# A change to a kernel

A Trainium2 kernel in Tile. Each change is traced through the code before it is run; then its result is given, and at the end why.

## The inputs

From the reference program:

~~~python
kernel_name = 'mk_perceiver_d1_seqx_r4_7f30c4'
~~~

The reference program's inputs, by name, type and shape:

~~~text
x: float32 [16, 64, 256]
ctx_1024: float32 [16, 1024, 256]
L0_xattn_cos: float32 [1024, 32]
L0_xattn_sin: float32 [1024, 32]
L0_xattn_ln_lat_g: float32 [256]
L0_xattn_ln_lat_b: float32 [256]
L0_xattn_ln_ctx_g: float32 [256]
L0_xattn_ln_ctx_b: float32 [256]
L0_xattn_Wq: float32 [256, 1024]
L0_xattn_Wkv: float32 [256, 2048]
L0_xattn_Wo: float32 [1024, 256]
L0_xattn_bo: float32 [256]
L0_attn_Wqkv: float32 [768, 256]
L0_attn_bqkv: float32 [768]
L0_attn_Wout: float32 [256, 256]
L0_attn_bout: float32 [256]
L0_attn_proj: float32 [16, 16, 64]
L0_ffn_Wg: float32 [256, 8]
L0_ffn_W1: float32 [8, 256, 1024]
L0_ffn_b1: float32 [8, 1024]
L0_ffn_W2: float32 [8, 1024, 256]
L0_ffn_b2: float32 [8, 256]
~~~

## The kernel

This version passes the check below. Parts that the changes do not touch are left out, as marked.

~~~python
from contextlib import ExitStack
import concourse.bass as bass
import concourse.tile as tile
from concourse import mybir
from concourse.bass import ds
from concourse.masks import make_identity
F32 = mybir.dt.float32
F32R = mybir.dt.float32r
F16 = mybir.dt.float16
AF = mybir.ActivationFunctionType
U32 = mybir.dt.uint32
I32 = mybir.dt.int32
ALU = mybir.AluOpType
AX = mybir.AxisListType
P = 128
D = 256
S = 1024
NT = 64
H = 16
DFF = 1024
NE = 8
PAY = 258
WS = 64.0
EMAX = 59874.14171519782
EMIN = 1.670170079024566e-05
class Ker:
    def __init__(self, ctx, tc, a, nb):
        self.tc, self.nc, self.a, self.nb = tc, tc.nc, a, nb
        self.ng = nb // 2
        self.cp = ctx.enter_context(tc.tile_pool(name="cp", bufs=1))
        self.dr = ctx.enter_context(tc.tile_pool(name="dr", bufs=2, space=bass.MemoryType.DRAM))
        self.pp = ctx.enter_context(tc.tile_pool(name="pp", bufs=2, space=bass.MemoryType.PSUM))
        nc = self.nc
        self.ident = self.cp.tile([P, P], F32, name="ident")
        make_identity(nc, self.ident)
        self.mhalf = self.cp.tile([P, 8], F32, name="mhalf")
        nc.gpsimd.memset(self.mhalf, -0.5)
        self.ones1 = self.cp.tile([1, P], F32, name="ones1")
        nc.gpsimd.memset(self.ones1, 1.0)
        self.x = {}
    def split(self, hi, lo, src, scale=1.0):
        nc = self.nc
        h = hi.bitcast(F32) if hi.dtype == F32R else hi
        nc.scalar.activation(hi, src, AF.Copy, scale=scale)
        if scale == 1.0:
            nc.vector.tensor_tensor(lo, src, h, ALU.subtract)
        else:
            nc.vector.scalar_tensor_tensor(lo, src, scale, h, ALU.mult, ALU.subtract)
    def rsig(self, pool, mv, n, tag):
        nc = self.nc
        v = pool.tile([P, n], F32, name=f"rv{tag}", tag=f"rv{tag}")
        nc.vector.tensor_scalar(v, mv[:, :, 1], 1e-5, None, ALU.add)
        r = pool.tile([P, n], F32, name=f"rr{tag}", tag=f"rr{tag}")
        nc.gpsimd.tensor_tensor(r, v, self.mhalf[:, :n], ALU.pow)
        nb = pool.tile([P, n], F32, name=f"rn{tag}", tag=f"rn{tag}")
        nc.vector.scalar_tensor_tensor(nb, mv[:, :, 0], -1.0, r, ALU.mult, ALU.mult)
        return r, nb
    def lnorm(self, pool, x, tag):
        nc = self.nc
        st = pool.tile([P, 6], F32, name=f"st{tag}", tag=f"st{tag}")
        nc.vector.bn_stats(st, x)
        mv = pool.tile([P, 1, 2], F32, name=f"mv{tag}", tag=f"mv{tag}")
        nc.vector.bn_aggr(mv[:, 0], st)
        r, nb = self.rsig(pool, mv, 1, tag)
        y = pool.tile([P, D], F32, name=f"y{tag}", tag=f"y{tag}")
        nc.vector.tensor_scalar(y, x, r, nb, ALU.mult, ALU.add)
        return y
    def transpose256(self, y):
        t = self.pp.tile([P, 2, P], F32, name="tr", tag="m")
        for kt in range(2):
            self.nc.tensor.transpose(t[:, kt], y[:, kt * P:(kt + 1) * P], self.ident)
        return t
    def weights(self, wp):
        nc, a, tc = self.nc, self.a, self.tc
        self.ct = wp.tile([P, S], F32, name="ct")
        self.sn = wp.tile([P, S], F32, name="sn")
        self.wkh = wp.tile([P, 2, 1024], F16, name="wkh")
        self.wkl = wp.tile([P, 2, 1024], F16, name="wkl")
        self.wvh = wp.tile([P, 2, 1024], F16, name="wvh")
        self.wvl = wp.tile([P, 2, 1024], F16, name="wvl")
        self.woh = wp.tile([P, 8, D], F16, name="woh")
        self.wol = wp.tile([P, 8, D], F16, name="wol")
        self.wq = wp.tile([P, 2, 1024], F32, name="wq")
        self.wqkv = wp.tile([P, 2, 768], F32, name="wqkv")
        self.wout = wp.tile([P, 2, D], F32, name="wout")
        self.proj = wp.tile([P, 2, 4, P], F32, name="proj")
        self.cols = wp.tile([P, 16], F32, name="cols")
        self.bo = wp.tile([P, D], F32, name="bo")
        self.bv = wp.tile([P, D], F32, name="bv")
# ... lines 90 to 133 stand in the diff
        self.x[g] = x
        nc.sync.dma_start(x, self.a["x"][g * P:(g + 1) * P, :])
        y = self.lnorm(sp, x, "a")
        y = self.lnorm(sp, y, "a")
        nc.gpsimd.tensor_tensor(x, x, self.bo, ALU.add)
        t = self.transpose256(y)
        latT = sp.tile([P, 2, P], F32, name="latT", tag="tT", bufs=2)
        for kt in range(2):
            nc.vector.tensor_scalar(latT[:, kt], t[:, kt], self.cols[:, 4 + kt:5 + kt],
                                    self.cols[:, 6 + kt:7 + kt], ALU.mult, ALU.add)
        yield
        for hf in range(2):
            ps = pp.tile([P, 4, P], F32, name="qps", tag="m")
            for i in range(4):
                for kt in range(2):
                    nc.tensor.matmul(ps[:, i], self.wq[:, kt, (hf * 4 + i) * P:(hf * 4 + i + 1) * P],
                                     latT[:, kt], start=(kt == 0), stop=(kt == 1))
            for b2 in range(2):
                qt = sp.tile([P, 4, 2, NT], F32, name="qbd", tag="qbd", bufs=5)
                nc.vector.tensor_tensor(
                    qt,
                    ps[:, :, b2 * NT:(b2 + 1) * NT].unsqueeze(2).broadcast_to([P, 4, 2, NT]),
                    self.hmask.unsqueeze(1).unsqueeze(3).broadcast_to([P, 4, 2, NT]),
                    ALU.mult)
                self.q[(2 * g + b2, hf)] = qt
            yield
    def zprep(self, b):
        nc, sp, pp, a = self.nc, self.sp, self.pp, self.a
        src = a["ctx"][b].rearrange("(p t) d -> p t d", t=8)
        for j in range(4):
            if j % 2 == 0:
                zth = sp.tile([P, 2, 512], F16, name="zth", tag="zth", bufs=3)
                ztl = sp.tile([P, 2, 512], F16, name="ztl", tag="ztl", bufs=3)
                self.zt[(b, j // 2)] = (zth, ztl)
            c = sp.tile([P, 2, D], F32, name="c", tag="c", bufs=4)
            nc.sync.dma_start(c, src[:, 2 * j:2 * j + 2, :])
            st = sp.tile([P, 2, 6], F32, name="cst", tag="cst")
            mv = sp.tile([P, 2, 2], F32, name="cmv", tag="cmv")
            for i in range(2):
                nc.vector.bn_stats(st[:, i], c[:, i])
                nc.vector.bn_aggr(mv[:, i], st[:, i])
            r, nb = self.rsig(sp, mv, 2, "c")
            for i in range(2):
                nc.gpsimd.tensor_scalar(c[:, i], c[:, i], r[:, i:i + 1], nb[:, i:i + 1],
                                        ALU.mult, ALU.add)
            nc.gpsimd.memset(c[:, :, 0:1], 1.0)
            yield
            t = pp.tile([P, 2, 2, P], F32, name="ztp", tag="m")
            for kt in range(2):
                for i in range(2):
                    nc.tensor.transpose(t[:, kt, i], c[:, i, kt * P:(kt + 1) * P], self.ident)
            dst = slice(j % 2 * 2 * P, (j % 2 * 2 + 2) * P)
            tf = t.rearrange("p k i s -> p k (i s)")
            nc.scalar.activation(zth[:, :, dst], tf, AF.Copy)
            nc.vector.tensor_tensor(ztl[:, :, dst], tf, zth[:, :, dst], ALU.subtract)
            self.c[(b, j)] = c
            yield
    def zsplit(self, b):
        nc, sp = self.nc, self.sp
        for j in range(4):
            c = self.c.pop((b, j))
            zh = sp.tile([P, 2, D], F32R, name="zh", tag="zh", bufs=5)
            zl = sp.tile([P, 2, D], F32R, name="zl", tag="zl", bufs=5)
            nc.scalar.activation(zh, c, AF.Copy)
            nc.gpsimd.tensor_tensor(zl, c, zh.bitcast(F32), ALU.subtract)
            self.z[(b, j)] = (zh, zl)
            yield
    def akeys(self, u):
        nc, sp, pp = self.nc, self.sp, self.pp
        b, hf = divmod(u, 2)
        for sc in range(2):
            zth, ztl = self.zt[(b, sc)]
            cs = slice(sc * 512, (sc + 1) * 512)
            for mp in range(2):
                k1 = sp.tile([P, 2, 512], F32, name="k1", tag="k1", bufs=6)
                qq = sp.tile([P, 2, 512], F32, name="qq", tag="qq", bufs=2)
                self.k[(u, sc, mp)] = k1
                for mi in range(2):
                    m = hf * 4 + mp * 2 + mi
                    ms = slice(m * P, (m + 1) * P)
                    ps = pp.tile([P, 512], F32, name="kps", tag="k")
                    n = 0
                    for w, zs in ((self.wkh, (zth, ztl)), (self.wkl, (zth,))):
                        for kt in range(2):
                            for z in zs:
                                nc.tensor.matmul(ps, w[:, kt, ms], z[:, kt],
                                                 start=(n == 0), stop=(n == 5))
                                n += 1
                    nc.vector.tensor_tensor(k1[:, mi], ps, self.ct[:, cs], ALU.mult)
                    nc.vector.tensor_tensor(qq[:, mi], ps, self.sn[:, cs], ALU.mult)
                    if mi == 1:
                        nc.gpsimd.dma_start(k1[0:64], qq[64:128], accum_op=ALU.add)
                        nc.gpsimd.dma_start(k1[64:128], qq[0:64], accum_op=ALU.add)
                    yield
    def bscore(self, u, st):
        nc, sp, pp = self.nc, self.sp, self.pp
        b, hf = divmod(u, 2)
        q = self.q[(b, hf)]
        ps = pp.tile([P, 512], F32, name="sps", tag="s")
        for i in range(4):
            k1 = self.k[(u, st // 4, i // 2)]
            nc.tensor.matmul(ps[:, i * P:(i + 1) * P], k1[:, i % 2, (st % 4) * P:(st % 4 + 1) * P],
# ... lines 236 to 243 left out
    def cacc(self, u, st):
        nc, sp, pp = self.nc, self.sp, self.pp
# ... lines 246 to 256 left out
    def epi(self, u):
        nc, sp, pp = self.nc, self.sp, self.pp
        b, hf = divmod(u, 2)
        g, b2 = divmod(b, 2)
# ... lines 261 to 271 left out
        oh = sp.tile([P, 2, 512], F16, name="oh", tag="oh", bufs=1)
        ol = sp.tile([P, 2, 512], F16, name="ol", tag="ol", bufs=1)
        self.split(oh, ol, of)
        yield
        ps = pp.tile([P, 4, NT], F32, name="vps", tag="m")
        for i in range(4):
            n = 0
            for w, os_ in ((self.wvh, (oh, ol)), (self.wvl, (oh,))):
                for kt in range(2):
                    for o in os_:
                        for h2 in range(2):
                            hl = 2 * i + h2
                            hc = (hf * 8 + hl) * 64
                            nc.tensor.matmul(ps[h2 * 64:(h2 + 1) * 64, i], w[:, kt, hc:hc + 64],
                                             o[:, kt, hl * NT:(hl + 1) * NT],
                                             start=(n == 0), stop=(n == 5))
                        n += 1
        if (b2, hf) == (0, 0):
            self.ath = sp.tile([P, 8, P], F16, name="ath", tag="ath")
            self.atl = sp.tile([P, 8, P], F16, name="atl", tag="atl")
        dst = (slice(None), slice(hf * 4, hf * 4 + 4), slice(b2 * NT, (b2 + 1) * NT))
        self.split(self.ath[dst], self.atl[dst], ps, 1.0 / WS)
        yield
        if (b2, hf) == (1, 1):
            ps = pp.tile([P, D], F32, name="wops", tag="m")
            n = 0
            for i in range(8):
                for at, w in ((self.ath, self.woh), (self.ath, self.wol), (self.atl, self.woh)):
# ... lines 300 to 302 left out
            nc.vector.scalar_tensor_tensor(x, ps, 1.0 / WS, x, ALU.mult, ALU.add)
            yield
            self.lo.append(self.linattn(g))
    def linattn(self, g):
        nc, sp, pp = self.nc, self.sp, self.pp
        x = self.x[g]
        y = self.lnorm(sp, x, "a")
        nc.gpsimd.tensor_tensor(x, x, self.bout, ALU.add)
# ... lines 311 to 313 left out
        yield
        ps = pp.tile([P, 4, P], F32, name="qkps", tag="m")
        for m in range(4):
            for kt in range(2):
                nc.tensor.matmul(ps[:, m], self.wqkv[:, kt, m * P:(m + 1) * P], yT[:, kt],
                                 start=(kt == 0), stop=(kt == 1))
        qk = sp.tile([P, 4, P], F32, name="qk", tag="qk", bufs=1)
        for m in range(4):
            nc.vector.tensor_scalar(qk[:, m], ps[:, m], self.cols[:, 8 + m:9 + m], None, ALU.add)
        ps = pp.tile([P, D], F32, name="vvps", tag="m")
        for kt in range(2):
            nc.tensor.matmul(ps, yT[:, kt], self.wqkv[:, kt, 512:768], start=(kt == 0), stop=(kt == 1))
        va = sp.tile([P, H, 17], F32, name="va", tag="va", bufs=1)
        nc.vector.tensor_tensor(va[:, :, 0:16], ps.rearrange("p (h d) -> p h d", d=16),
                                self.bv.rearrange("p (h d) -> p h d", d=16), ALU.add)
        nc.gpsimd.memset(va[:, :, 16:17], 1.0)
        yield
        cps = pp.tile([P, H, 17], F32, name="cps", tag="m")
        for hg in range(2):
            f = []
            for w in range(2):
                ps = pp.tile([P, 4, P], F32, name="fps", tag="m")
                for i in range(4):
                    nc.tensor.matmul(ps[:, i], self.proj[:, hg, i], qk[:, 2 * w + hg], start=True, stop=True)
                ft = sp.tile([P, 4, P], F32, name="ft", tag="ft", bufs=2)
                nc.scalar.activation(ft, ps, AF.Relu)
                f.append(ft)
            yield
            for hq in range(2):
                ps = pp.tile([P, 4, P], F32, name="atps", tag="m")
                for i in range(4):
                    pr, r0 = i, hq * 64
                    nc.tensor.matmul(ps[:, i], f[1][r0:r0 + 64, pr], f[0][r0:r0 + 64, pr],
                                     start=True, stop=True)
                am = sp.tile([P, 4, P], F32, name="am", tag="am", bufs=1)
                nc.vector.tensor_tensor(am, ps, self.cmask.unsqueeze(1).broadcast_to([P, 4, P]), ALU.mult)
# ... lines 350 to 352 left out
                yield
        nr = sp.tile([P, H, 1], F32, name="nr", tag="nr", bufs=1)
        nc.vector.tensor_scalar(nr, cps[:, :, 16:17], 1e-6, None, ALU.add)
        nc.vector.reciprocal(nr, nr)
        co = sp.tile([P, H, 16], F32, name="co", tag="co", bufs=1)
        nc.vector.tensor_tensor(co, cps[:, :, 0:16], nr.broadcast_to([P, H, 16]), ALU.mult)
        t = self.transpose256(co.rearrange("p h d -> p (h d)"))
        cT = sp.tile([P, 2, P], F32, name="cT", tag="tT", bufs=2)
        nc.scalar.copy(cT, t)
        yield
        ps = pp.tile([P, D], F32, name="lops", tag="m")
        for kt in range(2):
            nc.tensor.matmul(ps, cT[:, kt], self.wout[:, kt], start=(kt == 0), stop=(kt == 1))
        nc.vector.tensor_tensor(x, ps, x, ALU.add)
        yield
        yield from self.gate(g)
    def attention(self):
        tc = self.tc
        nu = 2 * self.nb
        self.c, self.q, self.z, self.zt, self.k, self.p = {}, {}, {}, {}, {}, {}
        with tc.tile_pool(name="wp", bufs=1) as wp:
# ... lines 374 to 387 stand in the diff
                def step(q):
                    while q:
                        try:
                            next(q[0])
                            return True
                        except StopIteration:
                            q.pop(0)
                    return False
                for u in range(nu + 1):
                    b, hf = divmod(u, 2)
                    ak = self.akeys(u + 1) if u + 1 < nu else iter(())
                    zp = iter(())
                    if b + 1 < self.nb:
                        zp = self.zsplit(b + 1) if hf else self.zprep(b + 1)
                    if u % 4 == 1 and u // 4 + 1 < self.ng:
                        qp = self.qprep(u // 4 + 1)
                    for st in range(8):
                        if u < nu:
                            self.bscore(u, st)
                        next(zp, None)
                        next(ak, None)
                        cu, cst = divmod(u * 8 + st - LAG, 8)
                        if 0 <= cu < nu:
# ... lines 411 to 417 stand in the diff
                        if not step(hi) or st % 2:
                            step(self.lo)
                for _ in ws:
                    pass
                while step(hi) or step(self.lo):
                    pass
                self.table(sp)
# ... lines 425 to 460 stand in the diff
        pay = sp.tile([P, 2, PAY], F32, name="pay", tag="pay", bufs=1)
        y = self.lnorm(sp, x, "a")
        for j in range(2):
            nc.gpsimd.tensor_copy(pay[:, j, :D], y)
            nc.gpsimd.tensor_scalar(pay[:, j, D + 1:D + 2], self.tid, 1.0, float(g * P), ALU.mult, ALU.add)
        t = self.transpose256(y)
        yT = sp.tile([P, 2, P], F32, name="yT", tag="tT", bufs=2)
        nc.scalar.copy(yT, t)
        yield
        ps = pp.tile([P, NE], F32, name="gps", tag="m")
        for kt in range(2):
            nc.tensor.matmul(ps, yT[:, kt], self.wg[:, kt], start=(kt == 0), stop=(kt == 1))
        lg = sp.tile([P, NE], F32, name="lg", tag="lg")
        nc.vector.tensor_copy(lg, ps)
        m8 = sp.tile([P, 8], F32, name="m8", tag="m8")
        nc.vector.max(m8, lg)
        ix = sp.tile([P, 8], U32, name="ix", tag="ix")
        nc.vector.max_index(ix, m8, lg)
        df = sp.tile([P, 1], F32, name="df", tag="df")
        nc.vector.tensor_tensor(df, m8[:, 1:2], m8[:, 0:1], ALU.subtract)
# ... lines 481 to 483 left out
        nc.vector.tensor_scalar(w[:, 0:1], e, 1.0, None, ALU.add)
        nc.vector.reciprocal(w[:, 0:1], w[:, 0:1])
        nc.vector.tensor_tensor(w[:, 1:2], e, w[:, 0:1], ALU.mult)
        nc.vector.tensor_scalar(pay[:, :, D], w, 1.0 / WS, None, ALU.mult)
# ... lines 488 to 490 left out
        for j in range(2):
            nc.vector.tensor_scalar(m[:, j], self.io[:, 0], ixf[:, j:j + 1], None, ALU.is_equal)
        mm = sp.tile([P, NE], F32, name="mm", tag="mm")
        nc.vector.tensor_tensor(mm, m[:, 0], m[:, 1], ALU.add)
        yield
        ps = pp.tile([P, NE], F32, name="rps", tag="m")
        nc.tensor.matmul(ps, self.tri, mm, start=True, stop=False)
        nc.tensor.matmul(ps, self.ones, self.msum, start=False, stop=True)
        rk = sp.tile([P, 1, NE], F32, name="rk", tag="rk")
        nc.vector.tensor_tensor(rk[:, 0], ps, self.io[:, 1], ALU.add)
        rr = sp.tile([P, 2, NE], F32, name="rr_", tag="rr_")
        nc.vector.tensor_tensor(rr, m, rk.broadcast_to([P, 2, NE]), ALU.mult)
        sf = sp.tile([P, 2], F32, name="sf", tag="sf")
        nc.vector.tensor_reduce(sf, rr, AX.X, ALU.add)
        si = [sp.tile([P, 1], U32, name=f"si{j}", tag=f"si{j}") for j in range(2)]
        for j in range(2):
            nc.vector.tensor_copy(si[j], sf[:, j:j + 1])
        nc.vector.tensor_tensor(self.msum, self.msum, mm, ALU.add)
        for j in range(2):
            nc.gpsimd.indirect_dma_start(self.buf, bass.IndirectOffsetOnAxis(ap=si[j], axis=0),
                                         pay[:, j], None)
        gw = sp.tile([P, NE], F32, name="gw", tag="gw")
        nc.vector.tensor_scalar(gw, m[:, 0], w[:, 0:1], None, ALU.mult)
        nc.vector.scalar_tensor_tensor(gw, m[:, 1], w[:, 1:2], gw, ALU.mult, ALU.add)
        yield
        t = pp.tile([P, P], F32, name="gtr", tag="m")
        nc.tensor.transpose(t[:NE], gw, self.ident)
        gT = sp.tile([NE, P], F32, name="gT", tag="gT")
        nc.vector.tensor_copy(gT, t[:NE])
        ps = pp.tile([P, D], F32, name="b2ps", tag="m")
        nc.tensor.matmul(ps, gT, self.b2, start=True, stop=True)
        nc.vector.tensor_tensor(x, ps, x, ALU.add)
        nc.sync.dma_start(self.a["out"][g * P:(g + 1) * P, :], x)
# ... lines 524 to 529 stand in the diff
                if q < 4:
                    kt, c = divmod(q, 2)
                    src = a["w1"][e, kt * P:(kt + 1) * P, c * 512:(c + 1) * 512]
                    dst = wf
                else:
                    f = 2 * (q - 4)
                    src = a["w2"][e, f * P:(f + 2) * P, :].rearrange("(f p) d -> p f d", p=P)
                    dst = wf.rearrange("p (f d) -> p f d", f=2)
# ... lines 538 to 548 stand in the diff
        nc.vector.tensor_copy(c[:, :, 0], ps[0:1])
        k = self.tc_
        b = sp.tile([1, NE, NE], F32, name="tb", tag="tb", bufs=1)
        nc.vector.tensor_tensor(b, c.broadcast_to([1, NE, NE]),
                                k[:, 0:64].rearrange("p (e r) -> p e r", e=NE), ALU.is_gt)
        t = sp.tile([1, 1, NE], F32, name="tt", tag="tt", bufs=1)
        nc.vector.tensor_reduce(t[:, 0], b, AX.X, ALU.add)
        nc.vector.tensor_tensor(b, t.broadcast_to([1, NE, NE]),
# ... lines 557 to 632 stand in the diff
        k = Ker(ctx, tc, a, nb)
        k.moe_setup()
        k.attention()
        k.moe()
def _layout(**i):
    import numpy as np
    f = lambda n: np.ascontiguousarray(np.asarray(i[n], dtype=np.float32))
    x, ctx = f("x"), f("ctx_1024")
    nb = x.shape[0]
    r = {}
    r["x"] = x.reshape(nb * NT, D)
    r["ctx"] = ctx
    for n in ("cos", "sin"):
        t = f("L0_xattn_" + n)
        t = t.reshape(P, 8, 32).transpose(2, 1, 0).reshape(32, S)
        r[n] = np.tile(t, (4, 1))
    perm = np.array([(2 * m + h2) * 64 + hf * 32 + j
                     for m in range(8) for hf in range(2) for h2 in range(2) for j in range(32)])
    wkv = f("L0_xattn_Wkv")
    r["wk"] = wkv[:, :1024][:, perm]
    r["wv"] = wkv[:, 1024:]
    r["wq"] = f("L0_xattn_Wq")[:, perm]
    r["wo"] = f("L0_xattn_Wo")
    r["bo"] = f("L0_xattn_bo")
    r["wqkv"] = f("L0_attn_Wqkv").T
    r["wout"] = f("L0_attn_Wout").T
    bq = f("L0_attn_bqkv")
    r["bv"] = bq[512:]
    r["bout"] = f("L0_attn_bout")
    pr = f("L0_attn_proj")
    pj = np.zeros((P, 2, 4, P), np.float32)
    for h in range(H):
        hl = h % 8
        pj[hl * 16:(hl + 1) * 16, h // 8, hl // 2, (hl % 2) * 64:(hl % 2 + 1) * 64] = pr[h]
    r["proj"] = pj
    col = lambda v: v.reshape(-1, P).T
    cg = f("L0_xattn_ln_ctx_g")
    r["gc0"] = cg[0:1]
    r["cols"] = np.concatenate(
        [col(cg), col(f("L0_xattn_ln_ctx_b")), col(f("L0_xattn_ln_lat_g")),
         col(f("L0_xattn_ln_lat_b")), col(bq[:512]), np.zeros((P, 4), np.float32)], axis=1)
    hm = np.zeros((P, 2), np.float32)
    for p in range(P):
        hm[p, (p // 32) % 2] = 0.125
# ... lines 677 to 689 stand in the diff
    r["w2"] = f("L0_ffn_W2")
    r["b1"] = f("L0_ffn_b1").reshape(NE, 8, P).transpose(0, 2, 1)
    r["b2"] = f("L0_ffn_b2")
    return {k: np.ascontiguousarray(v) for k, v in r.items()}
def kernel(**inputs):
    import numpy as np
    import concourse.bacc as bacc
    from concourse.bass_utils import run_bass_kernel_spmd as run
    nb = inputs["x"].shape[0]
    nc = bacc.Bacc("TRN2", target_bir_lowering=False, num_devices=1)
    arrays, args = {}, {}
    for name, v in _layout(**inputs).items():
        arrays[f"in_{name}_dram"] = v
        args[name] = nc.dram_tensor(f"in_{name}_dram", v.shape, mybir.dt.from_np(v.dtype),
                                    kind="ExternalInput").ap()
    args["out"] = nc.dram_tensor("out_0_dram", (nb * NT + P, D), F32, kind="ExternalOutput").ap()
# ... lines 706 to 708 left out
    return np.asarray(r.results[0]["out_0_dram"])[:nb * NT].reshape(nb, NT, D)
~~~

## The check

Each version is built for the chip and then run in the instruction-level simulator with its race detector on. The run must end, and the outputs must be finite and agree with the reference within bounds. A version can fail by a data race, a semaphore race, a deadlock, NaN or inf, wrong values, a read of memory that it has not written, or a refusal by the build. The simulator fills memory that was never written with NaN and refuses most reads of bytes that still belong to an earlier tile. Tile gives a tile its slot at its first write; tiles of one tag take their slots in the order in which the code first writes them, while other ready work may be reordered; a deadlock over slots is found when the kernel is built.

## Change 1, to the kernel above

~~~diff
--- before.py
+++ after.py
@@ -90,44 +90,61 @@
         self.bout = wp.tile([P, D], F32, name="bout")
         self.hmask = wp.tile([P, 2], F32, name="hmask")
         self.cmask = wp.tile([P, P], F32, name="cmask")
-        with tc.tile_pool(name="wtmp", bufs=2) as tp:
-            nc.scalar.dma_start(self.cols, a["cols"])
-            nc.sync.dma_start(self.hmask, a["hmask"])
-            for ap, row in ((self.bo, "bo"), (self.bv, "bv"), (self.bout, "bout")):
-                nc.scalar.dma_start(ap, a[row].partition_broadcast(P))
-            nc.sync.dma_start(self.ct, a["cos"])
-            nc.sync.dma_start(self.sn, a["sin"])
-            nc.vector.tensor_scalar(self.ct, self.ct, 1.0 / WS, None, ALU.mult)
-            nc.vector.tensor_scalar(self.sn[0:64], self.sn[0:64], 1.0 / WS, None, ALU.mult)
-            nc.vector.tensor_scalar(self.sn[64:128], self.sn[64:128], -1.0 / WS, None, ALU.mult)
-            nc.sync.dma_start(self.wq, a["wq"].rearrange("(k p) n -> p k n", p=P))
-            g0 = tp.tile([P, 1], F32, name="g0", tag="g0")
-            nc.scalar.dma_start(g0, a["gc0"].partition_broadcast(P))
-            for src, hi, lo in (("wk", self.wkh, self.wkl), ("wv", self.wvh, self.wvl)):
-                w = tp.tile([P, 2, 1024], F32, name="w", tag="w")
-                nc.sync.dma_start(w, a[src].rearrange("(k p) n -> p k n", p=P))
-                r0 = tp.tile([P, 1024], F32, name="r0", tag="r0")
-                nc.scalar.dma_start(r0, a[src][0:1, :].squeeze(0).partition_broadcast(P))
-                nc.vector.tensor_scalar(r0, r0, g0, None, ALU.mult)
-                w2 = tp.tile([P, 2, 1024], F32, name="w2", tag="w2")
-                for kt in range(2):
-                    nc.vector.scalar_tensor_tensor(
-                        w2[:, kt], w[:, kt], self.cols[:, kt:kt + 1], r0, ALU.mult, ALU.subtract)
-                for half in range(2):
-                    ps = self.pp.tile([P, 512], F32, name="bw", tag="m")
-                    for kt in range(2):
-                        nc.tensor.matmul(ps[0:1], self.cols[:, 2 + kt:3 + kt],
-                                         w[:, kt, half * 512:(half + 1) * 512],
-                                         start=(kt == 0), stop=(kt == 1))
-                    nc.vector.tensor_copy(w2[0:1, 0, half * 512:(half + 1) * 512], ps[0:1])
-                self.split(hi, lo, w2, WS)
-            w = tp.tile([P, 8, D], F32, name="wo_", tag="w")
-            nc.sync.dma_start(w, a["wo"].rearrange("(k p) n -> p k n", p=P))
-            self.split(self.woh, self.wol, w, WS)
-            nc.sync.dma_start(self.wqkv, a["wqkv"].rearrange("(k p) n -> p k n", p=P))
-            nc.sync.dma_start(self.wout, a["wout"].rearrange("(k p) n -> p k n", p=P))
-            nc.sync.dma_start(self.proj, a["proj"])
-            nc.sync.dma_start(self.cmask, a["cmask"])
+        nc.scalar.dma_start(self.cols, a["cols"])
+        self.g0 = wp.tile([P, 1], F32, name="g0")
+        nc.scalar.dma_start(self.g0, a["gc0"].partition_broadcast(P))
+    def kv_weights(self, src, hi, lo, c):
+        nc, sp, a = self.nc, self.sp, self.a
+        cs = slice(c * 512, (c + 1) * 512)
+        w = sp.tile([P, 2, 512], F32, name="w", tag="k1", bufs=6)
+        nc.sync.dma_start(w, a[src][:, cs].rearrange("(k p) n -> p k n", p=P))
+        r0 = sp.tile([P, 512], F32, name="r0", tag="p", bufs=2)
+        nc.scalar.dma_start(r0, a[src][0:1, cs].squeeze(0).partition_broadcast(P))
+        nc.vector.tensor_scalar(r0, r0, self.g0, None, ALU.mult)
+        w2 = sp.tile([P, 2, 512], F32, name="w2", tag="qq", bufs=2)
+        for kt in range(2):
+            nc.vector.scalar_tensor_tensor(
+                w2[:, kt], w[:, kt], self.cols[:, kt:kt + 1], r0, ALU.mult, ALU.subtract)
+        ps = self.pp.tile([P, 512], F32, name="bw", tag="m")
+        for kt in range(2):
+            nc.tensor.matmul(ps[0:1], self.cols[:, 2 + kt:3 + kt], w[:, kt],
+                             start=(kt == 0), stop=(kt == 1))
+        nc.vector.tensor_copy(w2[0:1, 0], ps[0:1])
+        self.split(hi[:, :, cs], lo[:, :, cs], w2, WS)
+    def tables(self):
+        nc, a = self.nc, self.a
+        nc.scalar.dma_start(self.ct, a["cos"])
+        nc.scalar.dma_start(self.sn, a["sin"])
+        nc.vector.tensor_scalar(self.ct, self.ct, 1.0 / WS, None, ALU.mult)
+        nc.vector.tensor_scalar(self.sn[0:64], self.sn[0:64], 1.0 / WS, None, ALU.mult)
+        nc.vector.tensor_scalar(self.sn[64:128], self.sn[64:128], -1.0 / WS, None, ALU.mult)
+    def q_weights(self):
+        nc, a = self.nc, self.a
+        nc.scalar.dma_start(self.hmask, a["hmask"])
+        nc.scalar.dma_start(self.bo, a["bo"].partition_broadcast(P))
+        for hf in range(2):
+            nc.scalar.dma_start(self.wq[:, :, hf * 512:(hf + 1) * 512],
+                                a["wq"][:, hf * 512:(hf + 1) * 512].rearrange("(k p) n -> p k n", p=P))
+    def late_weights(self):
+        nc, sp, a = self.nc, self.sp, self.a
+        for c in range(2):
+            self.kv_weights("wv", self.wvh, self.wvl, c)
+            yield
+        for c in range(2):
+            w = sp.tile([P, 4, D], F32, name="wo_", tag="k1", bufs=6)
+            cs = slice(c * 4, c * 4 + 4)
+            nc.sync.dma_start(w, a["wo"][c * 512:(c + 1) * 512].rearrange("(k p) n -> p k n", p=P))
+            self.split(self.woh[:, cs], self.wol[:, cs], w, WS)
+            yield
+        for ap, row in ((self.bv, "bv"), (self.bout, "bout")):
+            nc.sync.dma_start(ap, a[row].partition_broadcast(P))
+        nc.sync.dma_start(self.wqkv, a["wqkv"].rearrange("(k p) n -> p k n", p=P))
+        nc.sync.dma_start(self.wout, a["wout"].rearrange("(k p) n -> p k n", p=P))
+        yield
+        nc.sync.dma_start(self.proj, a["proj"])
+        nc.sync.dma_start(self.cmask, a["cmask"])
+        self.moe_consts()
+        yield
     def qprep(self, g):
         nc, sp, pp = self.nc, self.sp, self.pp
         x = sp.tile([P, D], F32, name="x", tag="x", bufs=3)
@@ -374,14 +391,25 @@
             self.weights(wp)
             with tc.tile_pool(name="sp", bufs=2) as sp:
                 self.sp = sp
-                for _ in self.zprep(0):
-                    pass
-                for _ in self.zsplit(0):
+                self.kv_weights("wk", self.wkh, self.wkl, 0)
+                zp = self.zprep(0)
+                for _ in range(4):
+                    next(zp)
+                self.tables()
+                ak = self.akeys(0)
+                for _ in range(2):
+                    next(ak)
+                self.q_weights()
+                for _ in zp:
                     pass
                 for _ in self.qprep(0):
                     pass
-                for _ in self.akeys(0):
+                for _ in ak:
                     pass
+                self.kv_weights("wk", self.wkh, self.wkl, 1)
+                for _ in self.zsplit(0):
+                    pass
+                lw, bi = self.late_weights(), self.bufinit()
                 hi, self.lo, qp = [], [], iter(())
                 ws = self.wsplit()
                 LAG = 2
@@ -411,7 +439,9 @@
                             self.cacc(cu, cst)
                             if cst == 7:
                                 hi.append(self.epi(cu))
-                        if st % 4 == 2:
+                        if u == 0:
+                            next(lw, None)
+                        elif next(bi, 0) == next(bi, 0) == 0 and st % 3 == 1:
                             next(ws, None)
                         if st % 2 == 1:
                             next(qp, None)
@@ -425,36 +455,40 @@
     def moe_setup(self):
         nc, a, cp = self.nc, self.a, self.cp
         n = self.ng * P
-        self.R = n
-        self.ntile = 2 * self.ng + NE - 1
+        self.R = max(n, 2 * P)
+        self.nx = max(2 * self.ng - 4, 8)
         dr1 = self.dr
         self.buf = dr1.tile([NE * self.R + P, PAY], F32, name="buf", bufs=1)
-        self.wd = dr1.tile([NE, P, 8192], F16, name="wd", bufs=1)
+        self.wd = dr1.tile([NE, P, 4096 + 8], F32, name="wd", bufs=1)
         self.wg = cp.tile([P, 2, NE], F32, name="wg")
-        nc.scalar.dma_start(self.wg, a["wg"].rearrange("(k p) n -> p k n", p=P))
         self.b2 = cp.tile([NE, D], F32, name="b2")
-        nc.scalar.dma_start(self.b2, a["b2"])
         self.io = cp.tile([P, 2, NE], F32, name="io")
-        nc.scalar.dma_start(self.io, a["iota"].partition_broadcast(P))
         self.tri = cp.tile([P, P], F32, name="tri")
-        nc.scalar.dma_start(self.tri, a["tri"])
         self.ones = cp.tile([P, P], F32, name="ones")
+        self.tid = cp.tile([P, 1], F32, name="tid")
+        self.msum = cp.tile([P, NE], F32, name="msum")
+        self.tc_ = cp.tile([1, 128 + NE * (self.nx + 1)], F32, name="tc_")
         nc.gpsimd.memset(self.ones, 1.0)
-        self.tid = cp.tile([P, 1], F32, name="tid")
-        nc.scalar.dma_start(self.tid, a["tid"])
-        self.msum = cp.tile([P, NE], F32, name="msum")
         nc.gpsimd.memset(self.msum, 0.0)
-        self.tc_ = cp.tile([1, 128 + NE * self.ntile], F32, name="tc_")
-        nc.scalar.dma_start(self.tc_, a["tabc"])
-        with self.tc.tile_pool(name="zp", bufs=1) as zp:
-            z = zp.tile([P, 4, PAY], F32, name="zrow")
-            nc.gpsimd.memset(z, 0.0)
-            nc.gpsimd.tensor_scalar(z[:, :, D + 1:D + 2], z[:, :, D + 1:D + 2], self.tid, float(n),
-                                    ALU.add, ALU.add)
-            for r in range(0, NE * self.R, 4 * P):
-                nc.sync.dma_start(self.buf[r:r + 4 * P].rearrange("(t p) d -> p t d", p=P), z)
-            nc.sync.dma_start(self.buf[NE * self.R:], z[:, 0])
-            nc.sync.dma_start(a["out"][n:n + P, :], z[:, 0, :D])
+    def moe_consts(self):
+        nc, a = self.nc, self.a
+        nc.sync.dma_start(self.wg, a["wg"].rearrange("(k p) n -> p k n", p=P))
+        nc.sync.dma_start(self.b2, a["b2"])
+        nc.sync.dma_start(self.io, a["iota"].partition_broadcast(P))
+        nc.sync.dma_start(self.tri, a["tri"])
+        nc.sync.dma_start(self.tc_, a["tabc"])
+    def bufinit(self):
+        nc, a, n = self.nc, self.a, self.ng * P
+        nc.sync.dma_start(self.tid, a["tid"])
+        z = self.sp.tile([P, 2, PAY], F32, name="zrow", tag="pay", bufs=1)
+        nc.gpsimd.memset(z, 0.0)
+        nc.gpsimd.tensor_scalar(z[:, :, D + 1:D + 2], self.tid.unsqueeze(1).broadcast_to([P, 2, 1]),
+                                1.0, float(n), ALU.mult, ALU.add)
+        nc.sync.dma_start(a["out"][n:n + P, :], z[:, 0, :D])
+        for r in range(0, NE * self.R + P, 2 * P):
+            m = min(2, (NE * self.R + P - r) // P)
+            nc.sync.dma_start(self.buf[r:r + m * P].rearrange("(t p) d -> p t d", p=P), z[:, :m])
+            yield
     def gate(self, g):
         nc, sp, pp = self.nc, self.sp, self.pp
         x = self.x.pop(g)
@@ -524,6 +558,9 @@
         yield
     def wsplit(self):
         nc, sp, a = self.nc, self.sp, self.a
+        b1 = sp.tile([P, NE, 8], F32, name="b1s", tag="b1s", bufs=1)
+        nc.sync.dma_start(b1, a["b1"].rearrange("e p f -> p e f"))
+        nc.sync.dma_start(self.wd[:, :, 4096:].rearrange("e p f -> p e f"), b1)
         for e in range(NE):
             for q in range(8):
                 wf = sp.tile([P, 512], F32, name="wf", tag="wf", bufs=2)
@@ -538,11 +575,12 @@
                 nc.sync.dma_start(dst, src)
                 wo = sp.tile([P, 2, 512], F16, name="wo2", tag="wo2", bufs=2)
                 self.split(wo[:, 0], wo[:, 1], wf, WS)
-                nc.sync.dma_start(self.wd[e, :, q * 1024:(q + 1) * 1024],
-                                  wo.rearrange("p h n -> p (h n)"))
+                nc.sync.dma_start(self.wd[e, :, q * 512:(q + 1) * 512],
+                                  wo.rearrange("p h n -> p (h n)").bitcast(F32))
                 yield
     def table(self, sp):
-        nc, pp, NTL = self.nc, self.pp, self.ntile
+        nc, pp, nx = self.nc, self.pp, self.nx
+        n1 = nx + 1
         ps = pp.tile([P, NE], F32, name="nps", tag="m")
         nc.tensor.matmul(ps, self.ones, self.msum, start=True, stop=True)
         c = sp.tile([1, NE, 1], F32, name="tcn", tag="tcn", bufs=1)
@@ -557,76 +595,97 @@
                                 k[:, 64:128].rearrange("p (e r) -> p e r", e=NE), ALU.mult)
         ce = sp.tile([1, 1, NE], F32, name="ce", tag="ce", bufs=1)
         nc.vector.tensor_reduce(ce[:, 0], b, AX.X, ALU.add)
-        d = sp.tile([1, NTL, NE], F32, name="td", tag="td", bufs=1)
+        d = sp.tile([1, n1, NE], F32, name="td", tag="td", bufs=1)
         ki = k[:, 128:].rearrange("p (i e) -> p i e", e=NE)
-        nc.vector.tensor_tensor(d, ce.broadcast_to([1, NTL, NE]), ki, ALU.is_le)
-        ei = sp.tile([1, NTL], F32, name="ei", tag="ei", bufs=1)
+        nc.vector.tensor_tensor(d, ce.broadcast_to([1, n1, NE]), ki, ALU.is_le)
+        ei = sp.tile([1, n1], F32, name="ei", tag="ei", bufs=1)
         nc.vector.tensor_reduce(ei, d, AX.X, ALU.add)
-        nc.vector.tensor_tensor(d, d, t.broadcast_to([1, NTL, NE]), ALU.mult)
-        st = sp.tile([1, NTL], F32, name="st_", tag="st_", bufs=1)
+        nc.vector.tensor_tensor(d, d, t.broadcast_to([1, n1, NE]), ALU.mult)
+        st = sp.tile([1, n1], F32, name="st_", tag="st_", bufs=1)
         nc.vector.tensor_reduce(st, d, AX.X, ALU.add)
-        ri = sp.tile([1, NTL], F32, name="ri", tag="ri", bufs=1)
+        ri = sp.tile([1, n1], F32, name="ri", tag="ri", bufs=1)
         nc.vector.tensor_tensor(ri, ki[:, :, 0], st, ALU.subtract)
-        nc.vector.tensor_scalar(ri, ri, float(P), None, ALU.mult)
+        nc.vector.tensor_scalar(ri, ri, float(P), float(2 * P), ALU.mult, ALU.add)
         nc.vector.scalar_tensor_tensor(ri, ei, float(self.R), ri, ALU.mult, ALU.add)
         nc.vector.tensor_scalar(ri, ri, float(NE * self.R), None, ALU.min)
+        self.tab = self.cp.tile([1, 2, n1], I32, name="tab")
+        nc.vector.tensor_copy(ri[:, nx:], ce[:, 0, NE - 1:])
         nc.vector.tensor_scalar(ei, ei, float(NE - 1), None, ALU.min)
-        self.tab = self.cp.tile([1, 2, NTL], I32, name="tab")
         nc.vector.tensor_copy(self.tab[:, 0], ei)
         nc.vector.tensor_copy(self.tab[:, 1], ri)
+    def expert_load(self, e, row, nt):
+        nc, mp = self.nc, self.mp
+        wt = mp.tile([P, 4096 + 8], F32, name="wt", tag="wt", bufs=4)
+        nc.sync.dma_start(wt, self.wd[ds(e, 1)].rearrange("o p n -> (o p) n"))
+        xg = mp.tile([P, nt, PAY], F32, name="xg", tag="xg", bufs=4)
+        nc.scalar.dma_start(xg, self.buf[ds(row, nt * P), :].rearrange("(t p) d -> p t d", p=P))
+        return wt, xg
+    def expert(self, wt, xg, nt):
+        nc, pp, mp, a = self.nc, self.pp, self.mp, self.a
+        N = nt * P
+        b1 = wt[:, 4096:]
+        wt = wt[:, :4096].bitcast(F16).rearrange("p (q h n) -> p q h n", q=8, h=2)
+        ti = mp.tile([P, nt, 1], U32, name="ti", tag="ti", bufs=4)
+        nc.vector.tensor_copy(ti, xg[:, :, D + 1:D + 2])
+        t = pp.tile([P, 2, nt, P], F32, name="xtr", tag="m")
+        for kt in range(2):
+            for i in range(nt):
+                nc.tensor.transpose(t[:, kt, i], xg[:, i, kt * P:(kt + 1) * P], self.ident)
+        xh = mp.tile([P, 2, N], F16, name="xh", tag="xh", bufs=3)
+        xl = mp.tile([P, 2, N], F16, name="xl", tag="xl", bufs=3)
+        self.split(xh, xl, t.rearrange("p k i n -> p k (i n)"))
+        nf = 4 // nt
+        hh = mp.tile([P, 8, N], F16, name="hh", tag="hh", bufs=2)
+        hl = mp.tile([P, 8, N], F16, name="hl", tag="hl", bufs=2)
+        for c in range(8 // nf):
+            ps = pp.tile([P, nf, N], F32, name="hps", tag="k")
+            for fi in range(nf):
+                f = c * nf + fi
+                n = 0
+                for h, xs in ((0, (xh, xl)), (1, (xh,))):
+                    for kt in range(2):
+                        for xx in xs:
+                            nc.tensor.matmul(
+                                ps[:, fi], wt[:, kt * 2 + f // 4, h, f % 4 * P:(f % 4 + 1) * P],
+                                xx[:, kt], start=(n == 0), stop=(n == 5))
+                            n += 1
+            hf = mp.tile([P, nf, N], F32, name="hf", tag="hf", bufs=3)
+            for fi in range(nf):
+                f = c * nf + fi
+                nc.scalar.activation(hf[:, fi], ps[:, fi], AF.Relu, bias=b1[:, f:f + 1], scale=1.0 / WS)
+            fs = slice(c * nf, (c + 1) * nf)
+            self.split(hh[:, fs], hl[:, fs], hf)
+        for i in range(nt):
+            ts_ = slice(i * P, (i + 1) * P)
+            ps = pp.tile([P, D], F32, name="eps", tag="s")
+            n = 0
+            for f in range(8):
+                fs = slice(f % 2 * D, (f % 2 + 1) * D)
+                for ht, h in ((hh, 0), (hh, 1), (hl, 0)):
+                    nc.tensor.matmul(ps, ht[:, f, ts_], wt[:, 4 + f // 2, h, fs],
+                                     start=(n == 0), stop=(n == 23))
+                    n += 1
+            y = mp.tile([P, D], F32, name="y", tag="y", bufs=4)
+            nc.vector.tensor_scalar(y, ps, xg[:, i, D:D + 1], None, ALU.mult)
+            nc.gpsimd.indirect_dma_start(a["out"], bass.IndirectOffsetOnAxis(ap=ti[:, i], axis=0),
+                                         y, None, compute_op=ALU.add)
     def moe(self):
-        nc, tc, a, pp = self.nc, self.tc, self.a, self.pp
+        nc, tc = self.nc, self.tc
+        n1 = min(6, self.nx)
+        def regs(i):
+            return (nc.sync.value_load(self.tab[0:1, 0, i:i + 1], min_val=0, max_val=NE - 1),
+                    nc.scalar.value_load(self.tab[0:1, 1, i:i + 1], min_val=0, max_val=NE * self.R))
         with tc.tile_pool(name="mp", bufs=2) as mp:
-            for i in range(self.ntile):
-                ev = nc.sync.value_load(self.tab[0:1, 0, i:i + 1], min_val=0, max_val=NE - 1)
-                rv = nc.sync.value_load(self.tab[0:1, 1, i:i + 1], min_val=0, max_val=NE * self.R)
-                xg = mp.tile([P, PAY], F32, name="xg", tag="xg", bufs=4)
-                nc.sync.dma_start(xg, self.buf[ds(rv, P), :])
-                b1 = mp.tile([P, 8], F32, name="b1", tag="b1", bufs=4)
-                nc.sync.dma_start(b1, a["b1"][ds(ev, 1)].rearrange("o p f -> (o p) f"))
-                wt = mp.tile([P, 8, 2, 512], F16, name="wt", tag="wt", bufs=4)
-                wsrc = self.wd[ds(ev, 1)].rearrange("o p (q h n) -> (o p) q h n", q=8, h=2)
-                for hf in range(2):
-                    nc.sync.dma_start(wt[:, hf * 4:hf * 4 + 4], wsrc[:, hf * 4:hf * 4 + 4])
-                ti = mp.tile([P, 1], U32, name="ti", tag="ti", bufs=4)
-                nc.vector.tensor_copy(ti, xg[:, D + 1:D + 2])
-                t = self.transpose256(xg[:, :D])
-                xh = mp.tile([P, 2, P], F16, name="xh", tag="xh")
-                xl = mp.tile([P, 2, P], F16, name="xl", tag="xl")
-                self.split(xh, xl, t)
-                hh, hl = [], []
-                for c in range(2):
-                    ps = pp.tile([P, 4, P], F32, name="hps", tag="k")
-                    for f in range(4):
-                        n = 0
-                        for h, xs in ((0, (xh, xl)), (1, (xh,))):
-                            for kt in range(2):
-                                for xx in xs:
-                                    nc.tensor.matmul(ps[:, f], wt[:, kt * 2 + c, h, f * P:(f + 1) * P],
-                                                     xx[:, kt], start=(n == 0), stop=(n == 5))
-                                    n += 1
-                    hf = mp.tile([P, 4, P], F32, name="hf", tag="hf")
-                    for f in range(4):
-                        nc.scalar.activation(hf[:, f], ps[:, f], AF.Relu,
-                                             bias=b1[:, c * 4 + f:c * 4 + f + 1], scale=1.0 / WS)
-                    h_ = mp.tile([P, 4, P], F16, name="hh", tag="hh", bufs=4)
-                    l_ = mp.tile([P, 4, P], F16, name="hl", tag="hl", bufs=4)
-                    self.split(h_, l_, hf)
-                    hh.append(h_)
-                    hl.append(l_)
-                ps = pp.tile([P, D], F32, name="eps", tag="s")
-                n = 0
-                for f in range(8):
-                    w = wt[:, 4 + f // 2]
-                    fs = slice(f % 2 * D, (f % 2 + 1) * D)
-                    for ht, h in ((hh, 0), (hh, 1), (hl, 0)):
-                        nc.tensor.matmul(ps, ht[f // 4][:, f % 4], w[:, h, fs],
-                                         start=(n == 0), stop=(n == 23))
-                        n += 1
-                y = mp.tile([P, D], F32, name="y", tag="y", bufs=3)
-                nc.vector.tensor_scalar(y, ps, xg[:, D:D + 1], None, ALU.mult)
-                nc.gpsimd.indirect_dma_start(a["out"], bass.IndirectOffsetOnAxis(ap=ti, axis=0),
-                                             y, None, compute_op=ALU.add)
+            self.mp = mp
+            for e in range(NE):
+                self.expert(*self.expert_load(e, e * self.R, 2), 2)
+            for i in range(n1):
+                self.expert(*self.expert_load(*regs(i), 1), 1)
+            if self.nx > n1:
+                m = nc.values_load(self.tab[0:1, 1, self.nx:self.nx + 1], min_val=0, max_val=self.nx)
+                with tc.If(m > n1):
+                    for i in range(n1, self.nx):
+                        self.expert(*self.expert_load(*regs(i), 1), 1)
 def perceiver_kernel(tc, a):
     nb = a["ctx"].shape[0]
     with ExitStack() as ctx:
@@ -677,13 +736,15 @@
     r["hmask"] = hm
     s, t = np.meshgrid(np.arange(P), np.arange(P), indexing="ij")
     r["cmask"] = ((s <= t) & (s // NT == t // NT)).astype(np.float32)
-    n, ntile = nb * NT, nb + NE - 1
+    n = nb * NT
+    nx = max(nb - 4, 8)
     e8 = np.arange(NE)
-    r["iota"] = np.stack([e8, e8 * n]).astype(np.float32)
+    r["iota"] = np.stack([e8, e8 * max(n, 2 * P)]).astype(np.float32)
     r["tri"] = (s < t).astype(np.float32)
     r["tid"] = np.arange(P, dtype=np.float32)[:, None]
     r["tabc"] = np.concatenate(
-        [np.tile(e8 * P, NE), (e8[None, :] <= e8[:, None]).ravel(), np.repeat(np.arange(ntile), NE)]
+        [np.tile((e8 + 2) * P, NE), (e8[None, :] <= e8[:, None]).ravel(),
+         np.repeat(np.arange(nx + 1), NE)]
     ).astype(np.float32)[None, :]
     r["wg"] = f("L0_ffn_Wg")
     r["w1"] = f("L0_ffn_W1")
~~~

### Trace

1. The hunks, in order.
- `weights`: pool `wtmp` goes. Loads move to `kv_weights` (tags `k1`, `p`, `qq`, PSUM `m`), `tables`, `q_weights` and `late_weights` (tag `k1`). `g0` moves to `wp`.
- `attention` prologue: `kv_weights("wk",…,0)`, four steps of `zprep(0)`, `tables`, two steps of `akeys(0)`, `q_weights`, the rest, `kv_weights("wk",…,1)`, `zsplit(0)`.
- Main loop: `lw` steps at u=0; later `bi`, then `ws` at `st % 3 == 1`.
- `moe_setup`: new `R` and `nx`; `wd` becomes F32 `[NE,P,4104]`; constants move to `moe_consts`; `bufinit` uses tag `pay`, `bufs=1`, and loads `tid`.
- `wsplit`: `b1` goes to `wd[:, :, 4096:]`; `wo` is stored through a bitcast.
- `table`: `n1 = nx+1`, offset `2*P`, count in `ri[:, nx:]`.
- `moe`: eight fixed tiles with nt=2, six dynamic tiles, the rest under `tc.If`.
- `_layout`: `iota` and `tabc`.

2. Are the prologue's reads written first? Four `next(zp)` cover j=0 and j=1, which fill `zt[(0,0)]` columns 0:256 and 256:512. Two `next(ak)` run sc=0, mp=0, m=0,1, reading `wkh` columns 0:256, `ct[:, 0:512]` and `sn`; `kv_weights(…,0)` and `tables` come earlier. The rest of `akeys(0)` has m≤3, columns below 512, and reads `zt[(0,1)]` after `for _ in zp`. `akeys(1)` needs columns 512:1024, written by `kv_weights(…,1)` before the loop. `qprep(0)` reads `bo`, `wq` and `hmask` after `q_weights`. Every read has its writer.

3. Can tag `k1` (6 slots) deadlock? Write order: w(wk,0), K0..K3 of u=0, w(wk,1) is six tiles.
- st0: `akeys(1)` tile A takes the slot of w(wk,0); `lw` w(wv,0) takes that of w(wk,1). Both depend only on their own `kv_weights`.
- st1: w(wv,1) takes the slot of w(wv,0), released by the matmuls and DVE ops of st0.
- st2: tile B takes the slot of w(wv,1). `wo_` c=0 then finds K0–K3, A and B live. K0 and K1 are last read by `bscore(0,3)` (`st // 4 == 0`), traced after it.
- `bscore(0,3)` needs q, K0, K1, an `s` bank and a `p` slot. The `s` and `p` tiles are released by earlier `bscore` and `kv_weights` steps, none reading `wo_`. So K0 and K1 free, and `wo_` c=0 and c=1 get slots.
- st4 and st6: C and D take the slots of the `wo_` tiles.

A slot comes at the first write and other ready work may be reordered, so no cycle forms from the printed lines.

4. Tags `p` and `qq`. `r0` is 2048 bytes and is released after the two `scalar_tensor_tensor`; `w2` is released after `split`. With LAG=2, `bscore(u,st)` is traced while the `ph`/`pl` pairs of st-2 and st-1 are live, and `cacc(st-2)` follows. At st0 the order is p0, r0; at st1 it is p1, then the second r0, and p0 is released within `bscore(0,0)` itself, by its `split`. That `bscore` does not read r0. `w2` of c=1 is written only after r0, and `qq` tiles written later queue behind it, but `bscore(0,0)` reads none. The `p` allocation in `bscore` is left out, so its `bufs` is not seen. The chain resolves.

5. Does `lw` finish in time? It has 2+2+1+1 = 6 yields, run at u=0 st0..5. `epi(0)` is appended when cu=0, cst=7, at u=1 st1, after `wvh` and `wvl`. `woh` is read at `epi(3)`; `gate(0)` later still. `tc_` is read in `table`. All are traced after their loads.

6. Does `bufinit` finish before `gate(0)`? It takes two steps per st from u=1: 16 per u. Steps needed: ceil((8R+128)/256), with R=64·nb, which is 2·nb+1. `epi(3)` is appended at u=4 st1 and takes about four steps, then `linattn` has about ten yields on `lo`, putting `gate(0)` near u=5 to 6. That allows 64 or more steps, enough for nb≤32 (65 steps end at u=5 st0). The scatter itself sits two yields into `gate`. `pay` shares the single slot with `z`, so its first write follows every fill DMA traced before. `tid` is loaded at u=1 st0. For nb≤32 the order holds.

7. `ws` drains in `for _ in ws` before `table` and `moe`, so all 64 pieces and `b1` land. `wo` is 1024 F16 = 512 F32 per partition, matching `q*512`. The read view `q h n` with q=8, h=2 gives n=512 from 8192 F16. Columns 4096:4104 are written for all experts, so `wt` holds no unwritten bytes. The `b1` DMAs have 32-byte contiguous runs on HWDGE with no cast.

8. Table arithmetic. `t[e]` counts r with c > (r+2)·128, r=0..7, the tiles beyond the first 256 rows, capped at 8. Row = ei·R + (i−st)·128 + 256. For i ≥ total, ei=8 and the `min` gives NE·R, the dummy block; `ei` is clamped to 7. `tabc` length is 64+64+8·(nx+1), matching `tc_`, since 2·ng = nb. The cap covers 1280 tokens per expert: always enough for nb≤16, and for nb=32 (mean 512) likely. Total extras: each token goes to two experts and an expert holds at most n tokens, so the sum is at most about 2·ng−4 ≤ nx, which keeps `max_val=self.nx`. Fixed tiles read rows e·R..e·R+256, within R.

9. Scatter-add indices. Filler rows carry index n+p, weight 0, and each DMA covers one tile i, so indices are unique within it. The Trainium skill, "DMA: Bandwidth & Descriptors", warns that accumulating DMAs on the same bytes must be ordered; Tile tracks these writes on `a["out"]`, and rows n..n+P are zeroed in `bufinit`. Operand `ti[:, i]` is `[P,1]` U32 at a 4-byte offset.

10. PSUM and matmuls. `xtr` nt=2 is 2·2·128·4 = 2048 bytes; `hps` is 2·256·4 = 2048. Groups in one bank run one after another: each fi finishes its six matmuls before the next `start`, and the Trainium skill, "PSUM — Partial Sum Buffer", says that flag clears bits, not data. The weight index `kt*2 + f//4`, `f%4*P` equals the old c,f mapping. The gpsimd op in `bufinit` touches SBUF only, with a step-0 free dim input.

11. Space. `mp` per partition: `wt` 4·16416, `xg` 4·2064, `xh`/`xl` 6·1024, `hh`/`hl` 4·4096, `hf` 3·2048, `y` 4·1024: about 107 KB, with `wp` and `sp` closed. `sp` gains `b1s`, 256 bytes plus little else; its total cannot be formed.

12. Registers and `If`. In `regs(i)` the value passed as `e` is loaded on sync and used by a sync DMA; the one passed as `row` is loaded on scalar and used by a scalar DMA. Tiles inside the `If` share tags with outer tiles whose readers are all traced earlier. The Trainium skill does not say how `values_load` builds.

13. Weighing. No certain fault was found. Possible ones, in order: a slot deadlock on `k1` at u=0 st2, a builder refusal around `tc.If` or SBUF space, and overflow of the cap for large nb. The riskiest access is `wo_` taking a `k1` slot, closed by `self.k[(u, st // 4, i // 2)]` releasing K0 and K1 at `bscore(0,3)` independently of it. The version is expected to pass.

Verdict before the run: it passes the check (chance of passing: 62 in 100).

### Result

The version passed the check.

## Why change 1 passed

A near version produced NaN or inf:

~~~text
NonfiniteError: b1s_1656 has 273 nan elements, 1.666259765625%
~~~

From that version to this one:

~~~diff
--- before.py
+++ after.py
@@ -460,5 +460,5 @@
         dr1 = self.dr
         self.buf = dr1.tile([NE * self.R + P, PAY], F32, name="buf", bufs=1)
-        self.wd = dr1.tile([NE, P, 8192 + 16], F16, name="wd", bufs=1)
+        self.wd = dr1.tile([NE, P, 4096 + 8], F32, name="wd", bufs=1)
         self.wg = cp.tile([P, 2, NE], F32, name="wg")
         self.b2 = cp.tile([NE, D], F32, name="b2")
@@ -561,5 +561,5 @@
         b1 = sp.tile([P, NE, 8], F32, name="b1s", tag="b1s", bufs=1)
         nc.sync.dma_start(b1, a["b1"].rearrange("e p f -> p e f"))
-        nc.sync.dma_start(self.wd[:, :, 8192:].rearrange("e p f -> p e f"), b1.bitcast(F16))
+        nc.sync.dma_start(self.wd[:, :, 4096:].rearrange("e p f -> p e f"), b1)
         for e in range(NE):
             for q in range(8):
@@ -576,6 +576,6 @@
                 wo = sp.tile([P, 2, 512], F16, name="wo2", tag="wo2", bufs=2)
                 self.split(wo[:, 0], wo[:, 1], wf, WS)
-                nc.sync.dma_start(self.wd[e, :, q * 1024:(q + 1) * 1024],
-                                  wo.rearrange("p h n -> p (h n)"))
+                nc.sync.dma_start(self.wd[e, :, q * 512:(q + 1) * 512],
+                                  wo.rearrange("p h n -> p (h n)").bitcast(F32))
                 yield
     def table(self, sp):
@@ -616,5 +616,5 @@
     def expert_load(self, e, row, nt):
         nc, mp = self.nc, self.mp
-        wt = mp.tile([P, 8 * 1024 + 16], F16, name="wt", tag="wt", bufs=4)
+        wt = mp.tile([P, 4096 + 8], F32, name="wt", tag="wt", bufs=4)
         nc.sync.dma_start(wt, self.wd[ds(e, 1)].rearrange("o p n -> (o p) n"))
         xg = mp.tile([P, nt, PAY], F32, name="xg", tag="xg", bufs=4)
@@ -624,6 +624,6 @@
         nc, pp, mp, a = self.nc, self.pp, self.mp, self.a
         N = nt * P
-        b1 = wt[:, 8192:].bitcast(F32)
-        wt = wt[:, :8192].rearrange("p (q h n) -> p q h n", q=8, h=2)
+        b1 = wt[:, 4096:]
+        wt = wt[:, :4096].bitcast(F16).rearrange("p (q h n) -> p q h n", q=8, h=2)
         ti = mp.tile([P, nt, 1], U32, name="ti", tag="ti", bufs=4)
         nc.vector.tensor_copy(ti, xg[:, :, D + 1:D + 2])
~~~

The fragile place is `wd`, which now holds F16 weight halves and F32 biases in one row. The message names `b1s` with 273 NaN at 1.666%, which gives 273 / 0.016663 = 16384 elements. As F32 the tile has 128·8·8 = 8192 elements; 16384 is its count as F16, the view `b1.bitcast(F16)` that the near version's DMA reads. The low half of an F32 value is mantissa bits. Read as F16, it is NaN when its five exponent bits are all ones (inf if its other ten are zero), about 1 in 32: 8192/32 = 256, close to 273.

The rule follows from the message's count: the simulator tests an operand for finiteness at the dtype of its view. The bytes themselves were valid biases. A plain DMA copies bytes, so harm on a chip is unlikely (not run).

This version declares `wd` and `wt` as F32 and stores `b1` uncast into `self.wd[:, :, 4096:]`. The punning goes the safe way: `wo…bitcast(F32)` packs two F16 values per word. The F32 exponent takes the upper value's five exponent bits plus three mantissa bits, so a finite F16 never gives all ones. The earlier kernel had no such view; it loaded `b1` straight from `a["b1"]` as F32.

The trace in hindsight. Step 7 confirmed sizes and writers for `wd` but never asked whether the punned views read as finite, the risk the near run shows; step 13 ranked the `k1` slot first instead. Step 11's "about 107 KB" recounts as 65664 + 8256 + 6144 + 16384 + 6144 + 4096 = 106688 bytes, about 104 KiB; as decimal KB it stands. Steps 4 and 6 rested on left-out lines (`p` in `bscore`, `epi`); step 8 guessed the routing. The pass settles, for the simulator, the `k1` slots, the `tc.If` build, SBUF space and the cap for these inputs.

To carry over. When a change packs F32 and F16 data into one buffer through `bitcast`, check what each DMA operand's bits mean at the dtype of its view: F32 viewed as F16 can yield NaN patterns that the simulator refuses, while finite F16 pairs viewed as F32 stay finite.
